# A change to a kernel

A Trainium2 kernel in raw Bass. Each change is traced through the code before it is run; then its result is given, and at the end why.

## The inputs

From the reference program:

~~~python
kernel_name = 'mk_dlrm_tower_d1_rec_r8_6bf48a'
~~~

The reference program's inputs, by name, type and shape:

~~~text
dense_ctx: float32 [512, 16]
ids: int32 [512, 39]
tbl_0: float32 [12500, 16]
tbl_1: float32 [1000, 16]
tbl_2: float32 [125000, 16]
tbl_3: float32 [1000, 16]
tbl_4: float32 [125000, 16]
tbl_5: float32 [12500, 16]
tbl_6: float32 [1000, 16]
tbl_7: float32 [125000, 16]
tbl_8: float32 [12500, 16]
tbl_9: float32 [1000, 16]
tbl_10: float32 [12500, 16]
tbl_11: float32 [125000, 16]
tbl_12: float32 [125000, 16]
tbl_13: float32 [125000, 16]
tbl_14: float32 [1250, 16]
tbl_15: float32 [1000, 16]
tbl_16: float32 [125000, 16]
tbl_17: float32 [1000, 16]
tbl_18: float32 [1250, 16]
tbl_19: float32 [12500, 16]
tbl_20: float32 [125000, 16]
tbl_21: float32 [12500, 16]
tbl_22: float32 [125000, 16]
tbl_23: float32 [125000, 16]
tbl_24: float32 [1000, 16]
tbl_25: float32 [1000, 16]
tbl_26: float32 [125000, 16]
tbl_27: float32 [1000, 16]
tbl_28: float32 [1250, 16]
tbl_29: float32 [125000, 16]
tbl_30: float32 [12500, 16]
tbl_31: float32 [125000, 16]
tbl_32: float32 [12500, 16]
tbl_33: float32 [12500, 16]
tbl_34: float32 [12500, 16]
tbl_35: float32 [125000, 16]
tbl_36: float32 [12500, 16]
tbl_37: float32 [12500, 16]
tbl_38: float32 [1000, 16]
W_top1: float32 [400, 512]
b_top1: float32 [512]
W_top2: float32 [512, 256]
b_top2: float32 [256]
W_top3: float32 [256, 1]
L0_rec_W0: float32 [128, 1521]
L0_rec_b0: float32 [128]
L0_rec_W1: float32 [128, 4992]
L0_rec_b1: float32 [128]
L0_rec_W2: float32 [128, 4992]
L0_rec_b2: float32 [128]
~~~

## The kernel

This version passes the check below. Lines that stand in the diff are not repeated here, as marked.

~~~python
import concourse.bass as bass
from concourse import mybir
from contextlib import ExitStack
FP32 = mybir.dt.float32
FP32R = mybir.dt.float32r
INT32 = mybir.dt.int32
ALU = mybir.AluOpType
ACT = mybir.ActivationFunctionType
AX = mybir.AxisListType
B, F, D, H, CTX = 512, 39, 16, 128, 16
TOP1, TOP2 = 512, 256
BLOCK_B, MACRO_B, TILE_B = 128, 32, 8
BLOCKS = B // BLOCK_B
MACROS = BLOCK_B // MACRO_B
TILES = MACRO_B // TILE_B
COLS = MACRO_B * D
SHIFTS = (F + 1) // 2
STACK = 3
ROWS = STACK * F
GROUPS = -(-SHIFTS // STACK)
SHIFT = [[k + GROUPS * i for i in range(STACK)] for k in range(GROUPS)]
GROUP_ROWS = [F * sum(s < SHIFTS for s in SHIFT[k]) for k in range(GROUPS)]
XX_ROWS = ROWS + GROUPS - 1
Z_RING = 3
QUADS = 10
# ... lines 26 to 34 stand in the diff
S_Z1 = 1
# ... lines 36 to 42 stand in the diff
C1 = TOP1 // 128
C2 = TOP2 // 128
W1_PARTS = 3
TILES_BLOCK = MACROS * TILES
CHAIN_TILE = 20
A_TILE = 5
SUM_TILE = 3
def need(engine, sem, value):
    if isinstance(value, int) and value <= 0:
        return
    engine.wait_ge(sem, value)
def build(nc, table, ids, base_d, eye_d, w0_d, w1_d, w2_d, b1_d, cols_d, wt1_d, wt2_d, ctx_d, out):
    with ExitStack() as ctx:
        def sb(name, shape, dt=FP32):
            return ctx.enter_context(nc.sbuf_tensor(name, shape, dt))
        def bank(name):
            return ctx.enter_context(nc.psum_tensor(name, [128, 512], FP32))
        def sem(name):
            return ctx.enter_context(nc.semaphore(name))
        row_of = sb("row_of", [ROWS, MACROS * BLOCKS * GATHERS], INT32)
        base = sb("base", [ROWS, MACROS * BLOCKS * GATHERS], INT32)
# ... lines 64 to 70 stand in the diff
        w2 = sb("w2", [H, F, H])
        g_all = sb("g_all", [H, GJ, BLOCK_B])
        w1_raw = g_all[:, 0:F, :].rearrange("k j h -> k (j h)")
        b1 = sb("b1", [128, H])
        cols = sb("cols", [128, C1 + 2 * C2 + 2])
        b2d = sb("b2d", [128, 1])
        wt1 = sb("wt1", [128, 3, TOP1])
        wt1c = sb("wt1c", [CTX, TOP1])
        wt2 = sb("wt2", [128, C1, TOP2])
        ctxt = sb("ctxt", [CTX, B])
        fac_a = sb("fac_a", [ROWS, 2, COLS])
# ... lines 82 to 87 stand in the diff
        x0t = sb("x0t", [128, 2, TILES, GJ])
        bd = sb("bd", [128, 2, TILES, TILE_B, GJ])
        start = sb("start", [128, 2, 3, H])
        prod = sb("prod", [128, 2, 4, 4 * H])
        parts = sb("parts", [128, 2, 8, H])
        chain = parts[:, :, 0:4, :]
        prod_sum = parts[:, :, 4:8, :].rearrange("p t a h -> p t (a h)")
        x2t = sb("x2t", [128, 2, H])
        z1 = sb("z1", [H, B])
        z2 = sb("z2", [H, BLOCK_B])
        z3 = sb("z3", [H, BLOCK_B])
        h1 = sb("h1", [128, C1, BLOCK_B])
        h2 = sb("h2", [128, C2, BLOCK_B])
        y = sb("y", [1, B])
        bt1 = [cols[:, c:c + 1] for c in range(C1)]
        bt2 = [cols[:, C1 + c:C1 + c + 1] for c in range(C2)]
        wt3 = [cols[:, C1 + C2 + c:C1 + C2 + c + 1] for c in range(C2)]
        b0 = cols[:, C1 + 2 * C2:C1 + 2 * C2 + 1]
        b2 = cols[:, C1 + 2 * C2 + 1:C1 + 2 * C2 + 2]
        p_u = [bank(f"p_u{i}") for i in range(RING)]
        p_x1 = bank("p_x1")
        p_g = bank("p_g")
        p_tower = bank("p_tower")
        idx_in = sem("idx_in")
        eye_in = sem("eye_in")
        w0_in = sem("w0_in")
        w1_in = [sem(f"w1_in{i}") for i in range(W1_PARTS)]
        w2_in = sem("w2_in")
        b1_in = sem("b1_in")
        cols_in = sem("cols_in")
# ... lines 118 to 123 stand in the diff
        w1l_made = sem("w1l_made")
        b2d_made = sem("b2d_made")
        x0_in = sem("x0_in")
        xx_in = sem("xx_in")
        xt_full = sem("xt_full")
        x0t_made = sem("x0t_made")
        a_in = [sem("a_in0"), sem("a_in1")]
        b_in = [sem(f"b_in{k}") for k in range(GROUPS)]
        z0_made = sem("z0_made")
        l0_added = sem("l0_added")
        x1f_made = sem("x1f_made")
        x1h_made = sem("x1h_made")
        x1l_made = sem("x1l_made")
        z1_made = sem("z1_made")
        bd_cleared = sem("bd_cleared")
        bd_in = [sem("bd_in0"), sem("bd_in1")]
        u_full = sem("u_full")
        a_scaled = sem("a_scaled")
        chained = sem("chained")
        summed = sem("summed")
        x2_made = sem("x2_made")
        g_full = sem("g_full")
        g_kept = sem("g_kept")
        z3_full = sem("z3_full")
        z3_made = sem("z3_made")
        h1_full = sem("h1_full")
        h1_made = sem("h1_made")
        h2_full = sem("h2_full")
        h2_made = sem("h2_made")
        y_full = sem("y_full")
        y_made = sem("y_made")
        stored = sem("stored")
        block = ctx.enter_context(nc.Block())
        def over_blocks(body):
            for n in range(BLOCKS):
# ... lines 159 to 185 stand in the diff
                                 ).then_inc(bd_in[par], 16)
            def body(n, has_prev, has_next):
                for m in range(MACROS):
                    M = n * MACROS + m
# ... lines 190 to 229 stand in the diff
                    p, m, t = tt % 2, tt // TILES, tt % TILES
                    pool.wait_ge(a_scaled, A_TILE * T + 3)
                    need(pool, x2_made, T - 1)
                    nc.gpsimd.tensor_tensor(out=prod_sum[:, p, :], in0=prod[:, p, 0, :], in1=prod[:, p, 1, :],
                                            op=ALU.add).then_inc(summed, 1)
                    for i in (2, 3):
                        pool.wait_ge(a_scaled, A_TILE * T + 2 + i)
# ... lines 237 to 259 stand in the diff
                nc.scalar.activation(x0t[:, par, :, 0:F],
# ... lines 261 to 273 stand in the diff
                act.wait_ge(g_full, T + 1)
                nc.scalar.activation(g_all[:, :, TILE_B * tt:TILE_B * (tt + 1)],
                                     p_g[:, 0:TILE_B * GJ].rearrange("h (b j) -> h j b", j=GJ),
                                     ACT.Copy).then_inc(g_kept, 1)
            def scale_quad(T, tt, q):
                p, par, t = tt % 2, (tt // TILES) % 2, tt % TILES
                act.wait_ge(u_full, QUADS * T + q + 1)
                if q == 0:
                    need(act, chained, CHAIN_TILE * (T - 2) + 4)
                    dst = start[:, p].rearrange("p a h -> p (a h)")
                else:
                    need(act, summed, SUM_TILE * (T - 2) + 3)
                    dst = prod[:, p, q // 2 - 1, :]
                u = p_u[(QUADS * tt + q) % RING]
                for i, j in enumerate(QUAD_J[q]):
                    last = nc.scalar.activation(dst[:, i * H:(i + 1) * H], u[:, i * H:(i + 1) * H], ACT.Copy,
                                                scale=x0t[:, par, t, j:j + 1])
                last.then_inc(a_scaled, 1)
            def tower_z(n):
                act.wait_ge(g_kept, TILES_BLOCK * (n + 1))
                nc.scalar.activation(z2[:], g_all[:, F, :], ACT.Copy).then_inc(z3_made, 1)
                act.wait_ge(z3_full, n + 1)
                nc.scalar.activation(z3[:], p_tower[:, 0:BLOCK_B], ACT.Identity, bias=b2d[:]).then_inc(z3_made, 1)
            def tower_h1(n, p_h1):
                act.wait_ge(h1_full, n + 1)
                for c in range(C1):
                    nc.scalar.activation(h1[:, c, :], p_h1[:, c * BLOCK_B:(c + 1) * BLOCK_B], ACT.Relu,
                                         bias=bt1[c]).then_inc(h1_made, 1)
            def tower_h2(n):
                act.wait_ge(h2_full, n + 1)
                for c in range(C2):
                    nc.scalar.activation(h2[:, c, :], p_tower[:, c * BLOCK_B:(c + 1) * BLOCK_B], ACT.Relu,
# ... lines 306 to 325 stand in the diff
                            if tt == 2:
                                need(act, z3_made, 2 * n)
                            keep_g(T - 2, (tt - 2) % TILES_BLOCK)
                        if has_prev and m == 0:
                            if s == S_Z3_OUT:
                                tower_z(n - 1)
                            if s == S_H1:
                                tower_h1(n - 1, p_tower)
                            if s == S_H2:
                                tower_h2(n - 1)
                            if s == S_Y:
# ... lines 337 to 355 stand in the diff
                keep_g(TILES_BLOCK * n + tt, tt)
            tower_z(n)
            tower_h1(n, p_u[0])
            tower_h2(n)
# ... lines 360 to 379 stand in the diff
            def chain_quad(T, tt, q):
                p, par, t = tt % 2, (tt // TILES) % 2, tt % TILES
                k = q // 2
                dve.wait_ge(u_full, QUADS * T + q + 1)
                if k == 0:
                    dve.wait_ge(a_scaled, A_TILE * T + 1)
                    need(dve, x2_made, T - 1)
                u = p_u[(QUADS * tt + q) % RING]
                for i, j in enumerate(QUAD_J[q]):
                    if k == 0:
                        add = b1[:] if i == 0 else start[:, p, i - 1, :]
                    else:
                        add = chain[:, p, i, :]
                        dve.wait_ge(chained, CHAIN_TILE * T + 4 * (k - 1) + i + 1)
                    nc.vector.scalar_tensor_tensor(
                        out=chain[:, p, i, :], in0=u[:, i * H:(i + 1) * H], scalar=x0t[:, par, t, j:j + 1],
                        in1=add, op0=ALU.mult, op1=ALU.add).then_inc(chained, 1)
            def fold_x2(T, p):
                dve.wait_ge(chained, CHAIN_TILE * (T + 1))
                dve.wait_ge(summed, SUM_TILE * (T + 1))
                need(dve, g_full, T - 1)
                nc.vector.tensor_reduce(out=x2t[:, p, :], in_=parts[:, p].rearrange("p a h -> p h a"),
                                        op=ALU.add, axis=AX.X).then_inc(x2_made, 1)
            def body(n, has_prev, has_next):
# ... lines 404 to 458 stand in the diff
                T0, q0 = divmod(QUADS * T + q - RING, QUADS)
                if T0 < 0:
                    return
                if q0 % 2 == 0:
                    pe.wait_ge(a_scaled, A_TILE * T0 + q0 // 2 + 1)
                else:
                    pe.wait_ge(chained, CHAIN_TILE * T0 + 4 * (q0 // 2 + 1))
            def quad(T, tt, q):
                par, t = (tt // TILES) % 2, tt % TILES
# ... lines 468 to 473 stand in the diff
                wl = w1l[:, js[0] * H:(js[-1] + 1) * H]
                nc.tensor.matmul(u, xh, wh, start=True, stop=False)
                nc.tensor.matmul(u, xh, wl, start=False, stop=False)
                nc.tensor.matmul(u, xl, wh, start=False, stop=True).then_inc(u_full, 1)
# ... lines 478 to 484 stand in the diff
            def tower_z3(n, j0, j1):
                if j0 == 0:
                    pe.wait_ge(g_kept, TILES_BLOCK * (n + 1))
                    pe.wait_ge(w2_in, 16)
                for j in range(j0, j1):
                    last = nc.tensor.matmul(p_tower[:, 0:BLOCK_B], w2[:, j, :], g_all[:, j, :],
                                            start=(j == 0), stop=(j == F - 1))
# ... lines 492 to 498 stand in the diff
                    nc.tensor.matmul(o, wt1[:, 0, h], z1[:, bass.ds(BLOCK_B * n, BLOCK_B)], start=(c == 0), stop=False)
                    nc.tensor.matmul(o, wt1c[:, h], ctxt[:, bass.ds(BLOCK_B * n, BLOCK_B)], start=False, stop=False)
            def tower_1_late(n, p_h1):
                pe.wait_ge(z3_made, 2 * (n + 1))
                for c in range(C1):
                    o, h = p_h1[:, c * BLOCK_B:(c + 1) * BLOCK_B], slice(c * 128, (c + 1) * 128)
                    nc.tensor.matmul(o, wt1[:, 1, h], z2[:], start=False, stop=False)
                    last = nc.tensor.matmul(o, wt1[:, 2, h], z3[:], start=False, stop=(c == C1 - 1))
                last.then_inc(h1_full, 1)
            def tower_2(n):
                for i in range(C1):
                    pe.wait_ge(h1_made, C1 * n + i + 1)
                    for c in range(C2):
                        last = nc.tensor.matmul(p_tower[:, c * BLOCK_B:(c + 1) * BLOCK_B], wt2[:, i, c * 128:(c + 1) * 128],
                                                h1[:, i, :], start=(i == 0 and c == 0),
                                                stop=(i == C1 - 1 and c == C2 - 1))
                last.then_inc(h2_full, 1)
            def tower_3(n):
                pe.wait_ge(h2_made, C2 * (n + 1))
                for i in range(C2):
# ... lines 519 to 538 stand in the diff
                            mm = (tt - 2) // TILES
                            layer2(T - 2, (tt - 2) % TILES_BLOCK, n * (MACROS // 2) + mm // 2, mm % 2)
                        if has_prev and m == 0:
                            if S_Z3 <= s < S_Z3_OUT:
                                tower_z3(n - 1, S_Z3_STEP * (s - S_Z3), min(F, S_Z3_STEP * (s - S_Z3 + 1)))
                            if s == S_H1:
                                pe.wait_ge(z3_made, 2 * n)
                                tower_1_early(n - 1, p_tower)
                                tower_1_late(n - 1, p_tower)
                            if s == S_H2:
                                pe.wait_ge(h1_made, C1 * n)
                                tower_2(n - 1)
# ... lines 551 to 562 stand in the diff
            pair = MACROS * BLOCKS // 2 - 1
            layer2(T - 1, TILES_BLOCK - 2, pair, 1)
            bank_free(T + 1, 0)
            tower_1_early(n, p_u[0])
            layer2(T, TILES_BLOCK - 1, pair, 1)
            tower_z3(n, 0, F)
            tower_1_late(n, p_u[0])
            tower_2(n)
            tower_3(n)
def kernel(**inputs):
    import numpy as np
    import concourse.bacc as bacc
    from concourse.bass_utils import run_bass_kernel_spmd
    x = {k: np.asarray(v) for k, v in inputs.items()}
    f32 = np.float32
    w0 = x["L0_rec_W0"].reshape(H, F, F)
    w0ab = np.zeros((STACK, F, 2, GROUPS, H), f32)
    for k in range(GROUPS):
        for i in range(STACK):
            a, b = (np.arange(F) - GROUPS * i) % F, (np.arange(F) + k) % F
            if SHIFT[k][i] < SHIFTS:
                w0ab[i, :, 0, k] = w0[:, a, b].T
            if 0 < SHIFT[k][i] < SHIFTS:
                w0ab[i, :, 1, k] = w0[:, b, a].T
    w0ab = w0ab.reshape(ROWS, 2 * GROUPS * H)
    w_j = {n: x[f"L0_rec_W{n}"].reshape(H, F, H).transpose(2, 1, 0).reshape(H, F * H) for n in (1, 2)}
    cols = np.concatenate([x["b_top1"].reshape(C1, 128).T, x["b_top2"].reshape(C2, 128).T,
                           x["W_top3"].reshape(C2, 128).T, x["L0_rec_b0"][:, None], x["L0_rec_b2"][:, None]], axis=1)
    sizes = [x[f"tbl_{f}"].shape[0] for f in range(F)]
    samples = np.pad(x["ids"].reshape(-1, MACRO_B, F), ((0, 0), (0, STACK * GATHERS - MACRO_B), (0, 0)))
    ids = samples.reshape(-1, STACK, GATHERS, F).transpose(1, 3, 0, 2).reshape(ROWS, -1)
    first_row = np.concatenate([[0], np.cumsum(sizes)[:-1]]).astype(np.int32)
    base = np.broadcast_to(np.tile(first_row, STACK)[:, None], ids.shape)
    arrays = {
        "table": np.concatenate([x[f"tbl_{f}"] for f in range(F)]),
        "ids": ids, "base": base,
        "eye": np.eye(2 * F, dtype=f32),
        "w0ab": w0ab, "w1": w_j[1], "w2": w_j[2],
        "b1": np.broadcast_to(x["L0_rec_b1"], (128, H)),
        "cols": cols, "wt1": x["W_top1"], "wt2": x["W_top2"], "ctx": x["dense_ctx"].T,
    }
    arrays = {k + "_in": np.ascontiguousarray(v) for k, v in arrays.items()}
    nc = bacc.Bacc("TRN2", target_bir_lowering=False, num_devices=1)
    def declare(name, a):
        return nc.dram_tensor(name, a.shape, mybir.dt.from_np(a.dtype), kind="ExternalInput").ap()
    args = [declare(name, a) for name, a in arrays.items()]
    out = nc.dram_tensor("out", (B, 1), FP32, kind="ExternalOutput").ap()
    build(nc, *args, out)
    result = run_bass_kernel_spmd(nc, [arrays], core_ids=[0])
    return result.results[0]["out"]
~~~

## The check

Each version is built for the chip and then run in the instruction-level simulator with its race detector on. The run must end, and the outputs must be finite and agree with the reference within bounds. A version can fail by a data race, a semaphore race, a deadlock, NaN or inf, wrong values, a read of memory that it has not written, or a refusal by the build. The simulator fills memory that was never written with NaN and refuses most reads of bytes that still belong to an earlier tile.

## Change 1, to the kernel above

~~~diff
--- before.py
+++ after.py
@@ -26,9 +26,19 @@
 GATHERS = -(-MACRO_B // STACK)
 GATHER_ROWS = [F * sum(c * GATHERS + g < MACRO_B for c in range(STACK)) for g in range(GATHERS)]
 STAGE_COLS = [D * min(GATHERS, MACRO_B - c * GATHERS) for c in range(STACK)]
-G_BATCH = [range(8, GATHERS), range(0, 3), range(3, 6), range(6, 8)]
-G_AHEAD = [2, 3, 3, 3]
 EMBS = 4
+FIRST_PARTS = [range(0, 3), range(3, 6), range(6, 8), range(8, GATHERS)]
+FIRST_G = [[(-((c - TILE_B * t) // STACK), -((c - TILE_B * (t + 1)) // STACK)) for c in range(STACK)]
+           for t in range(TILES)]
+FIRST_SAMPLES = [min(GATHERS, MACRO_B - c * GATHERS) for c in range(STACK)]
+REP_COLS = XX_ROWS
+F_X0, F_X0_OUT, F_PICK, F_PICK_OUT, F_XT_OUT, F_LAYER0, F_X1 = 0, 1, 3, 4, 5, 8, 9
+F_S_COLUMNS, F_S_XT = 31, 32
+F_S_PAIR = [30, 31, 32, 34, 35, 36, 37]
+F_S_ADD = [33, 34, 35, 36, 37, 38, 39]
+F_S_X1, F_S_Z1 = 39, 31
+GATHER_ORDER = [(M, g) for M in range(2, MACROS * BLOCKS) for g in range(GATHERS)]
+GATHER_QUOTA = [4] * 4 + [4, 4, 3, 3] + [3, 3, 3, 2] * (MACROS * BLOCKS - 2)
 S_COLUMNS = 2
 S_PAIR = [1 + 9 * k // 2 for k in range(GROUPS)]
 S_ADD = [s + 6 for s in S_PAIR]
@@ -36,7 +46,7 @@
 Q_X2 = 7
 Q_LAYER2 = 4
 S_Z3, S_Z3_STEP, S_Z3_OUT, S_H1, S_H2, S_Y = 15, 5, 23, 26, 31, 35
-QUAD_J = [list(range(36, 39))] + [list(range(4 * q, 4 * q + 4)) for q in range(9)]
+QUAD_J = [list(range(36, 39))] + [list(range(4 * q, 4 * q + 4)) for q in reversed(range(9))]
 SLOTS = TILES * QUADS
 RING = 5
 GJ = F + 1
@@ -64,7 +74,10 @@
         idx_all = sb("idx_all", [ROWS, MACROS * BLOCKS * GATHERS], INT32)
         emb = sb("emb", [ROWS, EMBS, GATHERS * D])
         xx = sb("xx", [XX_ROWS, 2, COLS])
-        eye = sb("eye", [2 * F, 2 * F])
+        eye = sb("eye", [ROWS, ROWS])
+        rep = sb("rep", [F, REP_COLS])
+        rep_a = sb("rep_a", [F, ROWS])
+        first_x0 = sb("first_x0", [F, COLS])
         w0 = sb("w0", [ROWS, GROUPS * H])
         w1h = sb("w1h", [H, F * H], FP32R)
         w1l = sb("w1l", [H, F * H], FP32R)
@@ -82,6 +95,7 @@
         fac_b = sb("fac_b", [ROWS, GROUPS, COLS])
         w0_parts = fac_b[:].rearrange("p k c -> p (k c)")[:, 0:2 * GROUPS * H].rearrange("p (a h) -> p a h", a=2)
         z0 = sb("z0", [ROWS, Z_RING, COLS])
+        first_z0 = z0[:].rearrange("p r c -> p (r c)")[:, 0:GROUPS * 128].rearrange("p (k c) -> p k c", c=128)
         x1f = sb("x1f", [H, COLS])
         x1h = sb("x1h", [H, 2, COLS], FP32R)
         x1l = sb("x1l", [H, 2, COLS], FP32R)
@@ -118,6 +132,23 @@
         tower_in = sem("tower_in")
         idx_made = sem("idx_made")
         gathered = [sem(f"gathered{i}") for i in range(EMBS)]
+        first_in = [sem(f"first_in{t}") for t in range(TILES)]
+        eye_cleared = sem("eye_cleared")
+        rep_in = sem("rep_in")
+        rep_a_made = sem("rep_a_made")
+        f_x0_full = sem("f_x0_full")
+        f_x0_made = sem("f_x0_made")
+        f_a_full = sem("f_a_full")
+        f_b_full = sem("f_b_full")
+        f_a_made = sem("f_a_made")
+        f_xt_full = sem("f_xt_full")
+        f_xt_made = sem("f_xt_made")
+        f_z_made = sem("f_z_made")
+        f_l0_full = sem("f_l0_full")
+        f_x1f_made = sem("f_x1f_made")
+        f_x1h_made = sem("f_x1h_made")
+        f_x1l_made = sem("f_x1l_made")
+        f_bd_in = sem("f_bd_in")
         ones_set = sem("ones_set")
         w0_summed = sem("w0_summed")
         w1h_made = sem("w1h_made")
@@ -159,27 +190,33 @@
                 body(n, n > 0, n < BLOCKS - 1)
         @block.sync
         def _(sp):
-            def spread(M, par, first=False):
+            def spread(M, par):
                 e = M % EMBS
-                sp.wait_ge(gathered[e], 16 * GATHERS * (M // EMBS + 1))
+                sp.wait_ge(gathered[e], 16 * GATHERS * (M // EMBS + (e > 0)))
                 at = 0
                 for c in range(STACK):
                     sp.dma_start(xx[0:F, par, at:at + STAGE_COLS[c]],
                                  emb[c * F:(c + 1) * F, e, 0:STAGE_COLS[c]]).then_inc(x0_in, 16)
                     at += STAGE_COLS[c]
-                sp.wait_ge(x0_in, 16 * STACK * (M + 1))
+                sp.wait_ge(x0_in, 16 * STACK * M)
                 for row in range(F, XX_ROWS, F):
                     rows = min(F, XX_ROWS - row)
                     sp.dma_start(xx[row:row + rows, par, :], xx[0:rows, par, :]).then_inc(xx_in, 16)
-                sp.wait_ge(xx_in, 16 * STACK * (M + 1))
+                sp.wait_ge(xx_in, 16 * STACK * M)
+                if M == 2:
+                    sp.wait_ge(f_z_made, 2 * TILES)
                 for i in range(STACK):
                     row = -GROUPS * i % F
                     sp.dma_start(fac_a[i * F:(i + 1) * F, par, :], xx[row:row + F, par, :]).then_inc(a_in[par], 16)
-                if first:
+                if M == 1:
                     sp.wait_ge(w0_summed, 1)
                 for k in range(GROUPS):
-                    need(sp, z0_made, GROUPS * (M - 1) + k + 1)
+                    need(sp, z0_made, GROUPS * (M - 2) + k + 1 if M > 1 else 0)
                     sp.dma_start(fac_b[0:GROUP_ROWS[k], k, :], xx[k:k + GROUP_ROWS[k], par, :]).then_inc(b_in[k], 16)
+            def place_first_bd(t, done):
+                for b in range(TILE_B):
+                    sp.dma_start(bd[b * D:(b + 1) * D, 0, t:t + 2, b, :], x0t[b * D:(b + 1) * D, 0, t:t + 2, :]
+                                 ).then_inc(done, 16)
             def place_bd(par):
                 for b in range(TILE_B):
                     sp.dma_start(bd[b * D:(b + 1) * D, par, :, b, :], x0t[b * D:(b + 1) * D, par, :, :]
@@ -190,40 +227,45 @@
                     if has_next or m < MACROS - 2:
                         spread(M + 2, m % 2)
                     elif m < MACROS - 1:
-                        sp.wait_ge(z0_made, GROUPS * (M + 2))
+                        sp.wait_ge(z0_made, GROUPS * (M + 1))
                     if has_next or m < MACROS - 1:
                         need(sp, g_full, TILES * M)
                         place_bd((m + 1) % 2)
             sp.dma_start(row_of[:], ids).then_inc(idx_in, 16)
             sp.dma_start(base[:], base_d).then_inc(idx_in, 16)
-            sp.dma_start(eye[:], eye_d).then_inc(eye_in, 16)
             sp.dma_start(fac_b[:].rearrange("p k c -> p (k c)")[:, 0:2 * GROUPS * H], w0_d).then_inc(w0_in, 16)
+            sp.dma_start(cols[:], cols_d).then_inc(cols_in, 16)
+            sp.dma_start(b1[:], b1_d).then_inc(b1_in, 16)
+            sp.wait_ge(first_in[0], 16 * len(FIRST_PARTS[0]))
             step = F * H // W1_PARTS
             for i in range(W1_PARTS):
-                sp.dma_start(w1_raw[:, i * step:(i + 1) * step], w1_d[:, i * step:(i + 1) * step]).then_inc(w1_in[i], 16)
-            sp.dma_start(cols[:], cols_d).then_inc(cols_in, 16)
-            sp.dma_start(b1[:], b1_d).then_inc(b1_in, 16)
-            spread(0, 0, first=True)
+                c = slice((W1_PARTS - 1 - i) * step, (W1_PARTS - i) * step)
+                sp.dma_start(w1_raw[:, c], w1_d[:, c]).then_inc(w1_in[i], 16)
+            sp.wait_ge(bd_cleared, 1)
+            sp.wait_ge(f_xt_made, 2)
+            place_first_bd(0, f_bd_in)
             spread(1, 1)
-            sp.wait_ge(x0t_made, 1)
-            sp.wait_ge(bd_cleared, 1)
-            place_bd(0)
+            sp.wait_ge(f_xt_made, TILES)
+            place_first_bd(2, bd_in[0])
             sp.dma_start(w2[:].rearrange("k j h -> k (j h)"), w2_d).then_inc(w2_in, 16)
             sp.dma_start(wt1[:], wt1_d[0:3 * 128, :].rearrange("(c p) n -> p c n", p=128)).then_inc(tower_in, 16)
             sp.dma_start(wt1c[:], wt1_d[3 * 128:3 * 128 + CTX, :]).then_inc(tower_in, 16)
             sp.dma_start(wt2[:], wt2_d.rearrange("(c p) n -> p c n", p=128)).then_inc(tower_in, 16)
-            sp.dma_start(ctxt[:], ctx_d).then_inc(tower_in, 16)
+            for c in range(STACK):
+                n, at = FIRST_SAMPLES[c], GATHERS * c
+                sp.dma_start(ctxt[:, c:MACRO_B:STACK], ctx_d[:, at:at + n], allow_slow_non_contiguous=True).then_inc(tower_in, 16)
+            sp.dma_start(ctxt[:, MACRO_B:B], ctx_d[:, MACRO_B:B]).then_inc(tower_in, 16)
             over_blocks(body)
             sp.wait_ge(y_made, BLOCKS)
             sp.dma_start(out.rearrange("b a -> a b"), y[:]).then_inc(stored, 16)
             sp.wait_ge(stored, 16)
         @block.gpsimd
         def _(pool):
-            def gather(M, g):
+            def gather(M, g, landed):
                 rows, e, at = GATHER_ROWS[g], M % EMBS, GATHERS * M + g
                 nc.gpsimd.indirect_dma_start(
                     out=emb[0:rows, e, g * D:(g + 1) * D], out_offset=None, in_=table,
-                    in_offset=bass.IndirectOffsetOnAxis(ap=idx_all[0:rows, at:at + 1], axis=0)).then_inc(gathered[e], 16)
+                    in_offset=bass.IndirectOffsetOnAxis(ap=idx_all[0:rows, at:at + 1], axis=0)).then_inc(landed, 16)
             def body(n, has_prev, has_next):
                 for tt in range(TILES_BLOCK):
                     T = n * TILES_BLOCK + tt
@@ -237,23 +279,43 @@
                         pool.wait_ge(summed, SUM_TILE * T + i - 1)
                         nc.gpsimd.tensor_tensor(out=prod_sum[:, p, :], in0=prod_sum[:, p, :], in1=prod[:, p, i, :],
                                                 op=ALU.add).then_inc(summed, 1)
-                    gathers = G_BATCH[t] if has_next or m < MACROS - G_AHEAD[t] else ()
-                    M = n * MACROS + m + G_AHEAD[t]
-                    if 0 in gathers:
-                        need(pool, x0_in, 16 * STACK * (M - EMBS + 1))
-                    for g in gathers:
-                        gather(M, g)
+                    at = sum(GATHER_QUOTA[:T])
+                    for M, g in GATHER_ORDER[at:at + GATHER_QUOTA[T]]:
+                        if g == 0 and M == EMBS:
+                            pool.wait_ge(f_x0_full, TILES)
+                        elif g == 0:
+                            need(pool, x0_in, 16 * STACK * (M - EMBS))
+                        gather(M, g, gathered[M % EMBS])
             pool.wait_ge(idx_made, 1)
-            for M in (0, 1):
-                for g in range(GATHERS):
-                    gather(M, g)
-            for g in range(8):
-                gather(2, g)
+            for t in range(TILES):
+                for g in FIRST_PARTS[t]:
+                    gather(0, g, first_in[t])
+            for g in range(GATHERS):
+                gather(1, g, gathered[1])
             over_blocks(body)
         @block.scalar
         def _(act):
+            def first_columns(t):
+                act.wait_ge(f_x0_full, t + 1)
+                nc.scalar.activation(first_x0[:, t * 128:(t + 1) * 128], p_x1[0:F, t * 128:(t + 1) * 128],
+                                     ACT.Copy).then_inc(f_x0_made, 1)
+            def first_factor(t):
+                act.wait_ge(f_a_full, t + 1)
+                nc.scalar.activation(fac_a[:, 0, t * 128:(t + 1) * 128], p_x1[0:ROWS, t * 128:(t + 1) * 128],
+                                     ACT.Copy).then_inc(f_a_made, 1)
+            def first_x0t(t):
+                act.wait_ge(f_xt_full, t + 1)
+                nc.scalar.activation(x0t[:, 0, t, 0:F], p_x1[:, t * 128:t * 128 + F], ACT.Copy).then_inc(f_xt_made, 1)
+            def first_x1(t):
+                c = slice(t * 128, (t + 1) * 128)
+                act.wait_ge(f_l0_full, t + 1)
+                nc.scalar.activation(x1f[:, c], p_x1[:, c], ACT.Identity, bias=b0).then_inc(f_x1f_made, 1)
+                act.wait_ge(f_x1f_made, t + 1)
+                nc.scalar.activation(x1h[:, 0, c], x1f[:, c], ACT.Copy).then_inc(f_x1h_made, 1)
             def evac_x0t(M, pair, par):
-                act.wait_ge(xt_full, M + 1)
+                act.wait_ge(xt_full, M)
+                if M == 2:
+                    act.wait_ge(f_bd_in, 16 * TILE_B)
                 need(act, chained, CHAIN_TILE * TILES * (M - 1))
                 need(act, a_scaled, A_TILE * TILES * (M - 1))
                 need(act, bd_in[par], 16 * TILE_B * pair)
@@ -261,13 +323,17 @@
                                      p_x1[:, 0:TILES * 2 * F].rearrange("p (t j) -> p t j", j=2 * F)[:, :, 0:F],
                                      ACT.Copy).then_inc(x0t_made, 1)
             def evac_x1(M):
-                act.wait_ge(l0_added, GROUPS * (M + 1))
-                need(act, z1_made, M)
-                need(act, x1l_made, M)
-                need(act, x1h_made, M)
+                act.wait_ge(l0_added, GROUPS * M)
+                act.wait_ge(z1_made, M)
+                if M == 1:
+                    act.wait_ge(f_x1l_made, TILES)
+                    act.wait_ge(f_x1h_made, TILES)
+                else:
+                    act.wait_ge(x1l_made, M - 1)
+                    act.wait_ge(x1h_made, M - 1)
                 nc.scalar.activation(x1f[:], p_x1[:], ACT.Identity, bias=b0).then_inc(x1f_made, 1)
             def make_x1h(M, par):
-                act.wait_ge(x1f_made, M + 1)
+                act.wait_ge(x1f_made, M)
                 need(act, u_full, SLOTS * (M - 1))
                 nc.scalar.activation(x1h[:, par, :], x1f[:], ACT.Copy).then_inc(x1h_made, 1)
             def keep_g(T, tt):
@@ -306,20 +372,35 @@
                                          bias=bt2[c]).then_inc(h2_made, 1)
             def tower_y(n):
                 act.wait_ge(y_full, n + 1)
-                nc.scalar.activation(y[0:1, bass.ds(BLOCK_B * n, BLOCK_B)], p_tower[0:1, 0:BLOCK_B],
+                at = 0
+                if n == 0:
+                    for c in range(STACK):
+                        nc.scalar.activation(y[0:1, at:at + FIRST_SAMPLES[c]], p_tower[0:1, c:MACRO_B:STACK], ACT.Copy)
+                        at += FIRST_SAMPLES[c]
+                nc.scalar.activation(y[0:1, BLOCK_B * n + at:BLOCK_B * (n + 1)], p_tower[0:1, at:BLOCK_B],
                                      ACT.Copy).then_inc(y_made, 1)
             def body(n, has_prev, has_next):
                 for m in range(MACROS):
                     M = n * MACROS + m
                     prepares = has_next or m < MACROS - 1
-                    act.wait_ge(x0t_made, M + 1)
+                    if M > 0:
+                        act.wait_ge(x0t_made, M)
                     for s in range(SLOTS):
                         tt = m * TILES + s // QUADS
                         q = s % QUADS
                         T = n * TILES_BLOCK + tt
-                        if prepares and s == S_COLUMNS:
+                        if M == 0 and tt < TILES - 1:
+                            if q == F_X0_OUT:
+                                first_columns(tt + 1)
+                            if q == F_PICK_OUT:
+                                first_factor(tt + 1)
+                            if q == F_XT_OUT:
+                                first_x0t(tt + 1)
+                            if q == F_X1:
+                                first_x1(tt + 1)
+                        if prepares and s == (F_S_XT if M == 0 else S_COLUMNS):
                             evac_x0t(M + 1, n * (MACROS // 2) + (m + 1) // 2, (m + 1) % 2)
-                        if prepares and s == S_ADD[-1]:
+                        if prepares and s == (F_S_X1 if M == 0 else S_ADD[-1]):
                             evac_x1(M + 1)
                             make_x1h(M + 1, (m + 1) % 2)
                         if q == Q_LAYER2 and (has_prev or tt > 1):
@@ -337,19 +418,31 @@
                                 tower_y(n - 1)
                         if q % 2 == 0:
                             scale_quad(T, tt, q)
-            step = F * H // W1_PARTS
-            for i in range(W1_PARTS):
+            def high_half(i):
+                c = slice((W1_PARTS - 1 - i) * F * H // W1_PARTS, (W1_PARTS - i) * F * H // W1_PARTS)
                 act.wait_ge(w1_in[i], 16)
-                nc.scalar.activation(w1h[:, i * step:(i + 1) * step], w1_raw[:, i * step:(i + 1) * step],
-                                     ACT.Copy).then_inc(w1h_made, 1)
+                nc.scalar.activation(w1h[:, c], w1_raw[:, c], ACT.Copy).then_inc(w1h_made, 1)
+            act.wait_ge(eye_cleared, 1)
+            act.dma_start(eye[0:2 * F, 0:2 * F], eye_d).then_inc(eye_in, 16)
+            act.dma_start(eye[2 * F:ROWS, 2 * F:ROWS], eye_d[0:F, 0:F]).then_inc(eye_in, 16)
+            for at in range(0, REP_COLS, F):
+                n = min(F, REP_COLS - at)
+                act.dma_start(rep[:, at:at + n], eye_d[0:F, 0:n]).then_inc(rep_in, 16)
+            act.wait_ge(rep_in, 16 * -(-REP_COLS // F))
+            for i in range(STACK):
+                at = -GROUPS * i % F
+                nc.scalar.activation(rep_a[:, i * F:(i + 1) * F], rep[:, at:at + F], ACT.Copy).then_inc(rep_a_made, 1)
             act.wait_ge(cols_in, 16)
             nc.scalar.mul(b2d[:], b2, float(D)).then_inc(b2d_made, 1)
             act.wait_ge(b2d_made, 1)
             act.wait_ge(ones_set, 1)
-            evac_x0t(0, 0, 0)
-            evac_x1(0)
-            make_x1h(0, 0)
-            act.wait_ge(w1l_made, W1_PARTS)
+            first_columns(0)
+            first_factor(0)
+            first_x0t(0)
+            high_half(0)
+            high_half(1)
+            first_x1(0)
+            high_half(2)
             over_blocks(body)
             n = BLOCKS - 1
             for tt in (TILES_BLOCK - 2, TILES_BLOCK - 1):
@@ -360,20 +453,41 @@
             tower_y(n)
         @block.vector
         def _(dve):
+            def first_products(t):
+                c = slice(t * 128, (t + 1) * 128)
+                dve.wait_ge(f_a_made, t + 1)
+                need(dve, f_l0_full, t)
+                for bank, ks in ((p_g, range(0, 4)), (p_tower, range(4, GROUPS))):
+                    n = len(ks)
+                    dve.wait_ge(f_b_full, 2 * t + (2 if ks[0] else 1))
+                    nc.vector.tensor_tensor(out=first_z0[:, ks[0]:ks[0] + n, :],
+                                            in0=bank[0:ROWS, 0:n * 128].rearrange("p (k c) -> p k c", c=128),
+                                            in1=fac_a[:, 0:1, c].to_broadcast([ROWS, n, 128]),
+                                            op=ALU.mult).then_inc(f_z_made, 1)
+            def first_x1l(t):
+                c = slice(t * 128, (t + 1) * 128)
+                dve.wait_ge(f_x1h_made, t + 1)
+                nc.vector.tensor_tensor(out=x1l[:, 0, c], in0=x1f[:, c], in1=x1h[:, 0, c].bitcast(FP32),
+                                        op=ALU.subtract).then_inc(f_x1l_made, 1)
             def product(M, pair, par, k):
                 rows = GROUP_ROWS[k]
-                dve.wait_ge(a_in[par], 16 * STACK * (pair + 1))
-                dve.wait_ge(b_in[k], 16 * (M + 1))
-                need(dve, l0_added, GROUPS * M + max(k - Z_RING + 1, 0))
+                dve.wait_ge(a_in[par], 16 * STACK * (pair + par))
+                dve.wait_ge(b_in[k], 16 * M)
+                if M == 1:
+                    dve.wait_ge(f_l0_full, TILES)
+                need(dve, l0_added, GROUPS * (M - 1) + max(k - Z_RING + 1, 0))
                 nc.vector.tensor_tensor(out=z0[0:rows, k % Z_RING, :], in0=fac_b[0:rows, k, :], in1=fac_a[0:rows, par, :],
                                         op=ALU.mult).then_inc(z0_made, 1)
             def make_x1l(M, par):
-                dve.wait_ge(x1h_made, M + 1)
+                dve.wait_ge(x1h_made, M)
                 need(dve, u_full, SLOTS * (M - 1))
                 nc.vector.tensor_tensor(out=x1l[:, par, :], in0=x1f[:], in1=x1h[:, par, :].bitcast(FP32),
                                         op=ALU.subtract).then_inc(x1l_made, 1)
             def sum_z1(M):
-                dve.wait_ge(x1f_made, M + 1)
+                if M == 0:
+                    dve.wait_ge(f_x1f_made, TILES)
+                else:
+                    dve.wait_ge(x1f_made, M)
                 nc.vector.tensor_reduce(out=z1[:, bass.ds(M * MACRO_B, MACRO_B)],
                                         in_=x1f[:].rearrange("h (b d) -> h b d", d=D),
                                         op=ALU.add, axis=AX.X).then_inc(z1_made, 1)
@@ -404,55 +518,104 @@
                 for m in range(MACROS):
                     M = n * MACROS + m
                     prepares = has_next or m < MACROS - 1
-                    dve.wait_ge(x0t_made, M + 1)
+                    if M > 0:
+                        dve.wait_ge(x0t_made, M)
+                    pairs = F_S_PAIR if M == 0 else S_PAIR
                     for s in range(SLOTS):
                         tt = m * TILES + s // QUADS
                         q = s % QUADS
                         T = n * TILES_BLOCK + tt
                         if q == Q_X2 and (has_prev or tt > 0):
                             fold_x2(T - 1, (tt + 1) % 2)
-                        if s == S_Z1:
+                        if M == 0 and q == 0:
+                            dve.wait_ge(f_xt_made, tt + 1)
+                        if s == (F_S_Z1 if M == 0 else S_Z1):
                             sum_z1(M)
+                        if M == 0 and 0 < tt and q == 0:
+                            first_x1l(tt)
+                        if M == 0 and tt < TILES - 1 and q == F_XT_OUT:
+                            first_products(tt + 1)
                         for k in range(GROUPS):
-                            if prepares and s == S_PAIR[k]:
+                            if prepares and s == pairs[k]:
                                 product(M + 1, n * (MACROS // 2) + (m + 1) // 2, (m + 1) % 2, k)
-                        if prepares and s == S_ADD[-1] + 1:
+                        if prepares and M > 0 and s == S_ADD[-1] + 1:
                             make_x1l(M + 1, (m + 1) % 2)
                         if q % 2 == 1:
                             chain_quad(T, tt, q)
+                        if M == 0 and s == F_S_X1:
+                            make_x1l(M + 1, (m + 1) % 2)
+            def low_half(i):
+                c = slice((W1_PARTS - 1 - i) * F * H // W1_PARTS, (W1_PARTS - i) * F * H // W1_PARTS)
+                dve.wait_ge(w1h_made, i + 1)
+                nc.vector.tensor_tensor(out=w1l[:, c], in0=w1_raw[:, c], in1=w1h[:, c].bitcast(FP32),
+                                        op=ALU.subtract).then_inc(w1l_made, 1)
+            nc.vector.memset(eye[:], 0.0).then_inc(eye_cleared, 1)
             dve.wait_ge(idx_in, 32)
             nc.vector.tensor_tensor(out=idx_all[:], in0=row_of[:], in1=base[:], op=ALU.add).then_inc(idx_made, 1)
+            nc.vector.memset(x0t[:], 1.0).then_inc(ones_set, 1)
             nc.vector.memset(bd[:], 0.0).then_inc(bd_cleared, 1)
-            nc.vector.memset(x0t[:], 1.0).then_inc(ones_set, 1)
             dve.wait_ge(w0_in, 16)
             nc.vector.tensor_tensor(out=w0[:], in0=w0_parts[:, 0], in1=w0_parts[:, 1], op=ALU.add).then_inc(w0_summed, 1)
-            step = F * H // W1_PARTS
-            for i in range(W1_PARTS):
-                dve.wait_ge(w1h_made, i + 1)
-                nc.vector.tensor_tensor(out=w1l[:, i * step:(i + 1) * step], in0=w1_raw[:, i * step:(i + 1) * step],
-                                        in1=w1h[:, i * step:(i + 1) * step].bitcast(FP32),
-                                        op=ALU.subtract).then_inc(w1l_made, 1)
+            first_products(0)
+            low_half(0)
+            first_x1l(0)
+            low_half(1)
+            low_half(2)
             dve.wait_ge(b1_in, 16)
-            for k in range(GROUPS):
-                product(0, 0, 0, k)
-            make_x1l(0, 0)
             over_blocks(body)
             T = TILES_BLOCK * BLOCKS - 1
             fold_x2(T, T % 2)
         @block.tensor
         def _(pe):
+            def first_x0_rows(t):
+                for i in range(t + 1):
+                    pe.wait_ge(first_in[i], 16 * len(FIRST_PARTS[i]))
+                need(pe, f_x1f_made, t)
+                o = p_x1[0:F, t * 128:(t + 1) * 128].rearrange("p (s d) -> p s d", d=D)
+                for c in range(STACK):
+                    g0, g1 = FIRST_G[t][c][0], min(FIRST_G[t][c][1], FIRST_SAMPLES[c])
+                    s0 = STACK * g0 + c - TILE_B * t
+                    last = nc.tensor.matmul(o[:, s0:TILE_B:STACK, :], eye[0:(c + 1) * F, c * F:(c + 1) * F],
+                                            emb[0:(c + 1) * F, 0, g0 * D:g1 * D].rearrange("p (g d) -> p g d", d=D),
+                                            start=True, stop=True)
+                last.then_inc(f_x0_full, 1)
+            def first_factors(t):
+                x0 = first_x0[:, t * 128:(t + 1) * 128]
+                pe.wait_ge(f_x0_made, t + 1)
+                need(pe, f_z_made, 2 * t)
+                nc.tensor.matmul(p_x1[0:ROWS, t * 128:(t + 1) * 128], rep_a[:], x0,
+                                 start=True, stop=True).then_inc(f_a_full, 1)
+                for k in range(GROUPS):
+                    o = p_g[0:ROWS, k * 128:(k + 1) * 128] if k < 4 else p_tower[0:ROWS, (k - 4) * 128:(k - 3) * 128]
+                    last = nc.tensor.matmul(o, rep[:, k:k + ROWS], x0, start=True, stop=True)
+                    if k in (3, GROUPS - 1):
+                        last.then_inc(f_b_full, 1)
+                pe.wait_ge(f_a_made, t + 1)
+                nc.tensor.transpose(p_x1[:, t * 128:t * 128 + F], x0, eye[0:F, 0:F]).then_inc(f_xt_full, 1)
+            def first_layer0(t):
+                pe.wait_ge(f_xt_made, t + 1)
+                for k in range(GROUPS):
+                    if k in (0, 4):
+                        pe.wait_ge(f_z_made, 2 * t + (2 if k else 1))
+                    rows = GROUP_ROWS[k]
+                    last = nc.tensor.matmul(p_x1[:, t * 128:(t + 1) * 128], w0[0:rows, k * H:(k + 1) * H],
+                                            first_z0[0:rows, k, :], start=(k == 0), stop=(k == GROUPS - 1))
+                last.then_inc(f_l0_full, 1)
             def columns_on_partitions(M, par):
-                pe.wait_ge(xx_in, 16 * STACK * (M + 1))
-                need(pe, x1f_made, M)
+                pe.wait_ge(xx_in, 16 * STACK * M)
+                if M == 1:
+                    pe.wait_ge(f_x1f_made, TILES)
+                else:
+                    pe.wait_ge(x1f_made, M - 1)
                 for t in range(TILES):
                     last = nc.tensor.transpose(p_x1[:, t * 2 * F:(t + 1) * 2 * F],
-                                               xx[0:2 * F, par, t * 128:(t + 1) * 128], eye[:])
+                                               xx[0:2 * F, par, t * 128:(t + 1) * 128], eye[0:2 * F, 0:2 * F])
                 last.then_inc(xt_full, 1)
             def add_group(M, k):
                 rows = GROUP_ROWS[k]
                 if k == 0:
-                    pe.wait_ge(x0t_made, M + 1)
-                pe.wait_ge(z0_made, GROUPS * M + k + 1)
+                    pe.wait_ge(x0t_made, M)
+                pe.wait_ge(z0_made, GROUPS * (M - 1) + k + 1)
                 nc.tensor.matmul(p_x1[:], w0[0:rows, k * H:(k + 1) * H], z0[0:rows, k % Z_RING, :],
                                  start=(k == 0), stop=(k == GROUPS - 1)).then_inc(l0_added, 1)
             def bank_free(T, q):
@@ -468,6 +631,8 @@
                 bank_free(T, q)
                 js = QUAD_J[q]
                 u = p_u[(QUADS * tt + q) % RING][:, 0:len(js) * H]
+                if T == 0:
+                    pe.wait_ge(w1l_made, W1_PARTS - js[0] * W1_PARTS // F)
                 xh = x1h[:, par, t * 128:(t + 1) * 128]
                 xl = x1l[:, par, t * 128:(t + 1) * 128]
                 wh = w1h[:, js[0] * H:(js[-1] + 1) * H]
@@ -478,7 +643,11 @@
             def layer2(T, tt, pair, par):
                 t, p = tt % TILES, tt % 2
                 pe.wait_ge(x2_made, T + 1)
-                pe.wait_ge(bd_in[par], 16 * TILE_B * (pair + 1))
+                if T < 2:
+                    pe.wait_ge(f_bd_in, 16 * TILE_B)
+                    pe.wait_ge(f_z_made, 2 * TILES)
+                else:
+                    pe.wait_ge(bd_in[par], 16 * TILE_B * (pair + 1))
                 need(pe, g_kept, T)
                 nc.tensor.matmul(p_g[:, 0:TILE_B * GJ], x2t[:, p, :], bd[:, par, t].rearrange("p b j -> p (b j)"),
                                  start=True, stop=True).then_inc(g_full, 1)
@@ -492,7 +661,7 @@
                 if j1 == F:
                     last.then_inc(z3_full, 1)
             def tower_1_early(n, p_h1):
-                pe.wait_ge(tower_in, 64)
+                pe.wait_ge(tower_in, 16 * (4 + STACK))
                 pe.wait_ge(z1_made, MACROS * (n + 1))
                 for c in range(C1):
                     o, h = p_h1[:, c * BLOCK_B:(c + 1) * BLOCK_B], slice(c * 128, (c + 1) * 128)
@@ -519,20 +688,31 @@
                     last = nc.tensor.matmul(p_tower[0:1, 0:BLOCK_B], wt3[i], h2[:, i, :], start=(i == 0), stop=(i == C2 - 1))
                 last.then_inc(y_full, 1)
             def prepare(M, par, s):
-                if s == S_COLUMNS:
+                if s == (F_S_COLUMNS if M == 1 else S_COLUMNS):
                     columns_on_partitions(M, par)
                 for k in range(GROUPS):
-                    if s == S_ADD[k]:
+                    if s == (F_S_ADD if M == 1 else S_ADD)[k]:
                         add_group(M, k)
             def body(n, has_prev, has_next):
                 for m in range(MACROS):
                     M = n * MACROS + m
-                    pe.wait_ge(x1h_made, M + 1)
-                    pe.wait_ge(x1l_made, M + 1)
+                    if M > 0:
+                        pe.wait_ge(x1h_made, M)
+                        pe.wait_ge(x1l_made, M)
                     for s in range(SLOTS):
                         tt = m * TILES + s // QUADS
                         q = s % QUADS
                         T = n * TILES_BLOCK + tt
+                        if M == 0 and q == 0:
+                            pe.wait_ge(f_x1h_made, tt + 1)
+                            pe.wait_ge(f_x1l_made, tt + 1)
+                        if M == 0 and tt < TILES - 1:
+                            if q == F_X0:
+                                first_x0_rows(tt + 1)
+                            if q == F_PICK:
+                                first_factors(tt + 1)
+                            if q == F_LAYER0:
+                                first_layer0(tt + 1)
                         if has_next or m < MACROS - 1:
                             prepare(M + 1, (m + 1) % 2, s)
                         if q == Q_LAYER2 and (has_prev or tt > 1):
@@ -551,12 +731,13 @@
                             if s == S_Y:
                                 tower_3(n - 1)
                         quad(T, tt, q)
-            pe.wait_ge(eye_in, 16)
+            pe.wait_ge(eye_in, 32)
+            pe.wait_ge(rep_in, 16 * -(-REP_COLS // F))
+            first_x0_rows(0)
+            pe.wait_ge(rep_a_made, STACK)
+            first_factors(0)
             pe.wait_ge(w0_summed, 1)
-            columns_on_partitions(0, 0)
-            for k in range(GROUPS):
-                add_group(0, k)
-            pe.wait_ge(w1l_made, W1_PARTS)
+            first_layer0(0)
             over_blocks(body)
             n = BLOCKS - 1
             T = TILES_BLOCK * BLOCKS - 1
~~~

### Trace

1. Hunks in order.
   - Constants: new first-macro tables (FIRST_*, F_*, F_S_*), a GATHER_ORDER and GATHER_QUOTA pair, and QUAD_J now descending.
   - Buffers: eye grows to [117,117]; rep, rep_a and first_x0 are new; first_z0 is a view of z0.
   - Semaphores: about twenty are added.
   - SP: macro 0 leaves spread; counts shift by one macro; w1 loads in reverse; bd for macro 0 is placed in two halves; ctxt columns are permuted.
   - Pool: macro 0 gathers go to first_in, those from macro 2 on follow the quota.
   - ACT, DVE and PE: per-tile first_* stages, shifted waits, a permuted y for block 0. ACT's `wait_ge(w1l_made, W1_PARTS)` is removed.

2. Constants: SHIFTS=20, GROUPS=7, ROWS=117, XX_ROWS=123, GATHERS=11, TILES=4, FIRST_SAMPLES=[11,11,10].
   FIRST_G, t=0: (0,3),(0,3),(0,2). t=1: (3,6),(3,5),(2,5). t=2: (6,8),(5,8),(5,8). t=3: (8,11),(8,11),(8,10).
   s0 for t=1 is 1,2,0, and `s0:8:3` has 3,2,3 members, equal to the g counts. For t=3 it is 0,1,2 with 3,3,2. Every g lies in FIRST_PARTS[0..t], and PE waits for all of those semaphores at their full totals.

3. Does `eye[0:(c+1)*F, ...]` meet NaN? The memset clears all 117 rows; both ACT DMAs wait for eye_cleared; PE waits for 32. For c=2 the moving operand is emb[0:117] with g up to 9. GATHER_ROWS[10]=78, and only c=0,1 read g=10, over at most 78 rows. All bytes are written.

4. rep holds the unit columns modulo 39, with four DMAs and a wait for 64. rep_a uses offsets 0, 32, 25, the same as fac_a's DMA rows. rep[:, k:k+117] ends at 123 for k=6. Bank columns: p_g takes k=0..3 (512), p_tower takes 384. first_z0 needs 896 of 1536 columns. DVE has one PSUM input and one SBUF input, which is legal.

5. p_x1 sharing between PE and ACT. first_x0_rows(t) waits for f_x1f_made>=t, first_factors for f_x0_made t+1, the transpose for f_a_made t+1, and first_layer0 for f_xt_made t+1. columns_on_partitions(1) waits for f_x1f_made 4. Each ACT read is finished before the next PE write to the bank, as the bank rule of the Trainium skill's PSUM page demands.

6. p_g: could layer2 overwrite factors? The last first_factors(3) is at tt=2 q=3, and layer2(0) at tt=2 q=4 waits for f_z_made 8. DVE makes the eighth at q=5, before chain quad 5, needing f_a_made 4 from ACT at q=4, ahead of keep_g. DVE's preceding chain quad 3 uses a quad PE has already issued. There is neither a cycle nor an overlap. first_factors(t) waits for f_z_made 2t, so DVE's earlier reads are over.

7. Slots of one tile, tt=0. PE q=0 issues rows, and ACT q=1 copies them. PE q=3 stops on f_a_made 2, met by ACT before its scale of quad 4. PE q=8 needs f_xt_made 2 (ACT q=5) and f_z_made 4 (DVE q=5). ACT q=9 makes x1, DVE makes x1l at the next q=0, and PE waits there for counts of 2. Every wait is met.

8. The last trip, s=30..39. Products for k=0..6 run at 30,31,32,34..37, and adds at 33..39. Product 3 at s=34 needs l0_added 1 from PE s=33, which needs x0t_made 1 from ACT s=32, after xt_full from PE s=31. Product 6 at 37 needs 4, from PE s=36, whose z0_made 4 comes from s=34. ACT s=39 waits for l0_added 7 and z1_made 1 (DVE s=31). DVE's make_x1l follows its chain at s=39. No cycle is present.

9. Shifted counts. Product M=1: a_in[1]>=48, b_in>=16. M=2: pair=1, par=0, a_in[0]>=48, its first wave. M=3: 96. z0 reuse after first_z0 is held by f_l0_full 4. spread(2) writes fac_a[0] after f_z_made 8. fac_b of M=2 waits for z0_made k+1. spread(3) overwrites xx[1] after spread(2)'s z0_made 7, which through l0_added and x0t_made covers PE's transposes.
   place_bd(1) at m=0 has no direct x0t_made wait; the same chain, z0_made 7 back to add_group(1,0)'s x0t_made 1, orders it.

10. Gathers. The order has 154 entries; quotas give 16 by T=3, 30 by T=7, then 11 per macro, so all are issued. M=2 is complete in T=2 and M=3 in T=5. M=4 starts at T=5 after f_x0_full 4, so PE has read emb[0]. M=5 waits for x0_in 48, that is spread(1). gathered[0] first counts at M=4, matching `M // EMBS + (e > 0)` =1. Later waves cannot fill an earlier wait, because x0_in comes after SP's gathered wait.

11. Is the removed w1l_made wait needed? w1_raw aliases g_all, which keep_g writes after g_full 1. PE has by then waited for w1l_made 3 at T=0 q=6, and that covers both DVE's reads and ACT's. Partial waits: js[0]=28 gives 1 (part covers j>=26), 24 gives 2 (j>=13), 12 gives 3. They suffice.

12. bd and x0t. f_bd_in gets 128 for tiles 0 and 1; bd_in[0] gets 128 for tiles 2 and 3. evac_x0t(2) waits for both, with pair=1. place_bd(0) for M=2 waits for g_full 4, so the old count cannot be mixed. ones_set precedes first_x0t on ACT, and bd_cleared precedes SP's copies. ACT's own x0t read as scale is ordered through f_xt_made, PE and u_full.

13. Permutation. Column 3g+c holds sample 11c+g. ctxt's strided destinations have 11,11,10 columns; tower_in reaches 112=16*7. y reads c:32:3 into runs at 0, 11, 22, then copies 32..127. z1 and g_all use the same permuted order. Only the last y write increments; the Trainium skill's PSUM page calls ScalarE's queue strict FIFO, so y_made is an in-order signal.

14. Startup: PE needs w0_summed, given by DVE before first_products(0). DVE low_half(0) needs ACT high_half(0), after first_x0t(0). SP's w1 load needs only first_in[0]. SP's later f_xt_made 2 needs nothing that SP has yet to issue. Space grows about 3.2 KB on roughly 191 KB, below 208 KiB.

15. No fault was found. The riskiest access is layer2's write of p_g and keep_g's write over w1_raw, closed by `pe.wait_ge(f_z_made, 2 * TILES)` and by the w1l_made waits in quad. Residual doubt lies in the many transitive orders and in the builder's acceptance of the strided ctxt DMA. The forecast is a pass.

Verdict before the run: it passes the check (chance of passing: 84 in 100).

### Result

The version passed the check. It also gave the right result on a Trainium2 chip.

## Why change 1 passed

A near version failed with a data race:

~~~text
PsumBankConflict: PSUM bank conflict (core 0): Activation READ(p_tower) and the earlier PE WRITE(p_tower) both use PSUM bank 7, partitions 0-31, and nothing orders them: the earlier instruction is PE instruction #11 and engine Activation is only synchronized with PE instructions through #4.
Prior Instruction I-7621 :  PE Matmult out=[dt.float32@p_tower_set+256:[[512, 117], [1, 128]]] in=[dt.float32@first_x0_set:[[512, 39], [1, 128]], dt.float32@rep_set+6:[[123, 39], [1, 117]]] start_tensor_calc=True stop_tensor_calc=True tile_size=(64, 128) tile_position=(0, 0)  update:S[f_b_full]++1
[cut]
~~~

From that version to this one:

~~~diff
--- before.py
+++ after.py
@@ -302,5 +302,5 @@
             def first_factor(t):
                 act.wait_ge(f_a_full, t + 1)
-                nc.scalar.activation(fac_a[:, 0, t * 128:(t + 1) * 128], p_tower[0:ROWS, 384:512],
+                nc.scalar.activation(fac_a[:, 0, t * 128:(t + 1) * 128], p_x1[0:ROWS, t * 128:(t + 1) * 128],
                                      ACT.Copy).then_inc(f_a_made, 1)
             def first_x0t(t):
@@ -576,6 +576,6 @@
                     g0, g1 = FIRST_G[t][c][0], min(FIRST_G[t][c][1], FIRST_SAMPLES[c])
                     s0 = STACK * g0 + c - TILE_B * t
-                    last = nc.tensor.matmul(o[:, s0:TILE_B:STACK, :], eye[:, c * F:(c + 1) * F],
-                                            emb[:, 0, g0 * D:g1 * D].rearrange("p (g d) -> p g d", d=D),
+                    last = nc.tensor.matmul(o[:, s0:TILE_B:STACK, :], eye[0:(c + 1) * F, c * F:(c + 1) * F],
+                                            emb[0:(c + 1) * F, 0, g0 * D:g1 * D].rearrange("p (g d) -> p g d", d=D),
                                             start=True, stop=True)
                 last.then_inc(f_x0_full, 1)
@@ -584,6 +584,5 @@
                 pe.wait_ge(f_x0_made, t + 1)
                 need(pe, f_z_made, 2 * t)
-                nc.tensor.matmul(p_tower[0:ROWS, 384:512],
-                                 rep_a[:], x0,
+                nc.tensor.matmul(p_x1[0:ROWS, t * 128:(t + 1) * 128], rep_a[:], x0,
                                  start=True, stop=True).then_inc(f_a_full, 1)
                 for k in range(GROUPS):
@@ -592,4 +591,5 @@
                     if k in (3, GROUPS - 1):
                         last.then_inc(f_b_full, 1)
+                pe.wait_ge(f_a_made, t + 1)
                 nc.tensor.transpose(p_x1[:, t * 128:t * 128 + F], x0, eye[0:F, 0:F]).then_inc(f_xt_full, 1)
             def first_layer0(t):
~~~

The easiest place to break is PSUM bank sharing while tile 0 is prepared. `first_factors` issues the factor matmul, then seven matmuls for k=0..6, and Activation copies the factor out after `act.wait_ge(f_a_full, t + 1)`, while PE continues.

In the near version the factor lay in `p_tower[0:ROWS, 384:512]`. The k=4..6 matmuls write `p_tower` columns 0 to 383, which are different columns of the same bank. Counting three `first_x0_rows` matmuls, the factor is PE instruction #4 and k=6 is #11. The message shows exactly that pair: output offset 256, rep offset 6, with Activation synchronized only through #4.

The rule, in the message and on the Trainium skill's PSUM page, is that two engines may not touch one bank and quadrant unordered, even at disjoint columns.

Now the factor is in `p_x1`, and k=0..6 write only `p_g` and `p_tower`. PE's next write to `p_x1` is the transpose, held by `pe.wait_ge(f_a_made, t + 1)`. DVE reads `p_tower` only after `f_b_full` reaches 2t+2, and PE rewrites it after `need(pe, f_z_made, 2 * t)`. This version passed in the simulator and gave the right result on the chip. Moving the factor without the added wait is not run.

The trace in hindsight. The forecast was right. Step 5 decided it: it matched each PE write of `p_x1` in the first_* stages with the Activation read before it, including the transpose's wait for `f_a_made`. Step 6 closed the DVE side of `p_g` and `p_tower`. Step 15 ranked layer2's write of `p_g` and keep_g's write over `w1_raw` as riskiest, while the near version broke at the factor's bank. The result settles both stated doubts for this run: the transitive orders and the builder's acceptance of the strided `ctxt` DMA.

To carry over. When a change adds a PSUM result that another engine copies out while PE keeps issuing matmuls, list every PE write to that bank after the one the reader waits for, whatever its columns, and find the wait that holds the first of them.
